# A change to a kernel

A Trainium2 kernel in raw Bass for eight cores. Each change is traced through the code before it is run; then its result is given, and at the end why.

## The inputs

The reference program's inputs, by name, type and shape, before any split over the cores:

~~~text
L0_attn_a_x: float32 [4, 512, 256]
L0_attn_a_qkv_w: float32 [16, 48]
L0_attn_a_conv_w0: float32 [8, 1, 3, 3]
L0_attn_a_conv_b0: float32 [8]
L0_attn_a_conv_w1: float32 [8, 1, 3, 3]
L0_attn_a_conv_b1: float32 [8]
L0_attn_a_proj_w: float32 [16, 16]
L0_attn_a_proj_b: float32 [16]
L0_attn_a_ln_w: float32 [16]
L0_attn_a_ln_b: float32 [16]
L0_attn_b_w_qkv: float32 [768, 256]
L0_attn_b_b_qkv: float32 [768]
L0_ffn_gate_W_packed: int32 [2048, 128]
L0_ffn_gate_scales: float32 [2048, 8]
L0_ffn_up_W_packed: int32 [2048, 128]
L0_ffn_up_scales: float32 [2048, 8]
L0_ffn_down_W_packed: int32 [256, 1024]
L0_ffn_down_scales: float32 [256, 64]
~~~

## The kernel

This version passes the check below. Parts that the changes do not touch are left out, as marked.

~~~python
from contextlib import ExitStack
import numpy as np
import concourse.bass as bass
from concourse import mybir
P = 128
CORES = 8
PAIR = 2
ROWS, D = 512, 256
RT = ROWS // P
OWN = ROWS // PAIR
QT = OWN // P
GRP = 32
OGRP = GRP // PAIR
KT = D // P
CH = 16
HCH = CH // 2
WIN = 8
HALVES = D // (WIN * CH)
WG = RT * HALVES
BLK = WIN * HCH
F = 2048
NCH = F // P
QB = 32
NH, HD = 16, 16
HG = P // HD
OW = 2 * HD + 1
CHUNK = 4
PR = 3
EPS = 1e-5
NEG = -1e30
X_EXP = 11
W_EXP = 12
I_EXP = -8
WB_EXP = 6
MAX_EXP = 8
MQK, MKQ = 2 * P, P // PAIR
C_ID = 0
C_MQK = C_ID + P
C_MKQ = C_MQK + MQK
C_COS = C_MKQ + MKQ
C_SIN = C_COS + ROWS
C_ALL = C_SIN + ROWS
QK_STRIP = {1: (0, 512), 0: (512, 256)}
KQ_STRIP = {3: (0, 64), 0: (64, 256), 1: (320, 192), 2: (512, 128)}
STRIPS = 640
PAD = MKQ
SIDE = PAD + STRIPS // 2
KEYS_OF = ({0: (0, P), 1: (1, 0)}, {0: (0, 2 * P), 1: (1, P), 2: (1, 2 * P), 3: (0, 0)})
PICKED = 4
MATRICES = ("gate", "up", "down")
QUARTERS = 4
PIECE = F // QUARTERS
PIECES = ((0, 0), (1, 0), (2, 0), (0, 1), (1, 1), (2, 1), (0, 2), (1, 2), (2, 2), (0, 3), (1, 3), (2, 3))
READY = {piece: n + 1 for n, piece in enumerate(PIECES)}
EARLY = 3
SIGNALS = """
# ... lines 57 to 74 left out
LASTING = """
x_taken x_rows_in attn_b_weights_in a_back0 a_back1 codes_in0 codes_in1 codes_in2 codes_decoded weight_f32_ready weight_hi_ready weight_lo_ready x_out_stored
""".split() + [f"scales_in{n}" for n in range(len(PIECES))]
def program(nc, x, x_rows, a_qkv_blocks, a_shifted_blocks, a_proj_blocks, a_taps, a_conv_bias, a_proj_w, a_rows,
# ... lines 79 to 82 left out
    ALU = mybir.AluOpType
    ACT = mybir.ActivationFunctionType
    AX = mybir.AxisListType
    ctx = ExitStack()
    with ctx:
        def sb(name, shape, dt=f32):
            return ctx.enter_context(nc.sbuf_tensor(name, shape, dt))
        s = {}
        for name in SIGNALS + LASTING:
            s[name] = ctx.enter_context(nc.semaphore(name))
# ... lines 93 to 112 left out
        wb_hi = sb("wb_hi", [P, KT, 5, NH * HD], f16)
        wb_lo = sb("wb_lo", [P, KT, 5, NH * HD], f16)
# ... lines 115 to 134 left out
        xh, xl = (row_memory[:, (6 + n) * ROWS:(7 + n) * ROWS].bitcast(f16).rearrange("p (k r) -> p k r", k=KT)
                  for n in range(2))
# ... lines 137 to 140 left out
        PRODUCTS = 2 * WG * WIN * WIN * HCH
        CODES_AT = PRODUCTS
        QKV_AT = CODES_AT + 3 * F + 3 * F // 4
        TEMPS_AT = QKV_AT + 2 * F
        arena = sb("arena", [P, TEMPS_AT + 3 * RT * D])
        arena_at = [0]
        def part(shape, dt=f32):
            n = int(np.prod(shape[1:]))
            size = n * mybir.dt.size(dt) // 4
            at = arena_at[0]
            arena_at[0] = at + size
            assert arena_at[0] <= TEMPS_AT + 3 * RT * D
            v = arena[0:shape[0], at:at + size]
            if dt != f32:
                v = v.bitcast(dt)
            names = "abcd"[:len(shape) - 1]
            if len(names) == 1:
                return v
            return v.rearrange(f"p ({' '.join(names)}) -> p {' '.join(names)}",
                               **{k: n for k, n in zip(names, shape[1:])})
        banks = ctx.enter_context(nc.psum_tensor("banks", [P, 8, 512], f32))
        def bank(i, n=1):
            return banks[:, i:i + n, :].rearrange("p a b -> p (a b)")
        def chain(eng, sem):
            count = [0]
            def link(ins):
                count[0] += 1
                ins.then_inc(sem, 1)
                eng.wait_ge(sem, count[0])
            return link
        def ln_gather(dve, link, tiles):
            for j in tiles:
                ins = nc.vector.bn_aggr(mv[:, j, :], stats[:, j, :])
            link(ins)
            here = slice(tiles[0], tiles[-1] + 1)
            nc.vector.tensor_scalar(veps[:, here], mv[:, here, 1], EPS, 2.0 ** (-2 * X_EXP), ALU.add, ALU.mult
                                    ).then_inc(s["var_ready"], 1)
        def ln_root(pool, tiles, n=0):
            pool.wait_ge(s["var_ready"], n + 1)
            here = slice(tiles[0], tiles[-1] + 1)
            nc.gpsimd.tensor_tensor(rstd[:, here], veps[:, here], half_neg[:, here], ALU.pow).then_inc(s["rstd_ready"], 1)
        def ln_apply(dve, src, tiles, n=0):
            dve.wait_ge(s["rstd_ready"], n + 1)
            for j in tiles:
                nc.vector.tensor_scalar(xn[:, j, :], src[:, j, :], mv[:, j, 0:1], rstd[:, j:j + 1],
                                        ALU.subtract, ALU.mult).then_inc(s["xn_ready"], 1)
        def keep_clock(o, count):
            for _ in range(count):
                nc.tensor.matmul(o, w_hi[0][:, F - P:F], w_hi[0][:, F - ROWS:F], start=True, stop=True)
        def turned_bank(n, kt):
            return bank((6, 4)[n] + kt)
        def transpose_rows(pe, columns, wait_products, parts):
            keep_clock(bank(0), wait_products)
            for n, tiles in enumerate(parts):
                for j in tiles:
                    pe.wait_ge(s["xn_ready"], j + 1)
                    for kt in range(KT):
                        ins = nc.tensor.transpose(turned_bank(n, kt)[:, j * P:(j + 1) * P], columns(xn[:, j, :], kt), ident)
                ins.then_inc(s["xt_ready"], 1)
                keep_clock(bank(0), 1)
# ... lines 201 to 217 left out
        R = 3
# ... lines 219 to 222 left out
        LAG = 2
# ... lines 224 to 242 left out
        def wb_piece(w, n):
            return w.rearrange("p k n -> p (k n)")[:, n * D * KT:(n + 1) * D * KT]
        wb_parts = [w[:].rearrange("p k w n -> p k (w n)") for w in (wb_hi, wb_lo)]
        def window_view(t, br, which=None):
            v = t[:, :, which, :] if which is not None else t.rearrange("p a b c -> p a (b c)")
            v = v.rearrange("p a (b c) -> p a b c", c=HCH)
            return v if br == 0 else v.rearrange("p a b c -> p b a c")
        def by_channel(br, g):
            if br:
                return tuple(qk_cols[:, w, g] for w in range(2))
            return tuple(qkv_rows[:, g, w, :].rearrange("p (c t) -> p c t", t=WIN) for w in range(2))
        def by_token(br, which):
            if br:
                return v_cols[:, :, which, :].rearrange("p a (t c) -> p t a c", c=HCH)
            return qkv_rows[:, :, 2 + which, :].rearrange("p g (t c) -> p g t c", c=HCH)
        BYTE_LOW = 0x0F0F0F0F
        FLOAT_BITS = -0x71FF7200
# ... lines 260 to 272 left out
        def decode_values(dve, n):
            m, c2 = PIECES[n]
            dve.wait_ge(s["codes_decoded"], n + 1)
            dve.wait_ge(s[f"scales_in{n}"], 16)
            if n >= 2:
                dve.wait_ge(s["weight_lo_ready"], n - 1)
            g = scale[m][:, c2 * PIECE:(c2 + 1) * PIECE].unsqueeze(1).broadcast_to([P, 2, PIECE])
            nc.vector.scalar_tensor_tensor(wf[n % 2][:].rearrange("p (e n) -> p e n", e=2), mag[n % 2][:],
                                           rpow2[:, m:m + 1], g, ALU.mult, ALU.mult
                                           ).then_inc(s["weight_f32_ready"], 1)
        def piece_of(w, n):
            m, c2 = PIECES[n]
            if m < 2:
                return w[m][:].rearrange("p (k f) -> p k f", k=KT)[:, :, c2 * PIECE:(c2 + 1) * PIECE]
            return w[m][:, 2 * c2 * PIECE:2 * (c2 + 1) * PIECE].rearrange("p (c e h) -> p e c h", e=2, h=D)
        def values_of(n):
            o = wf[n % 2][:].rearrange("p (e n) -> p e n", e=2)
            return o if PIECES[n][0] < 2 else o.rearrange("p e (c h) -> p e c h", h=D)
        def weight_hi(act, n):
            act.wait_ge(s["weight_f32_ready"], n + 1)
            nc.scalar.activation(piece_of(w_hi, n), values_of(n), ACT.Copy).then_inc(s["weight_hi_ready"], 1)
        def weight_lo(dve, n):
            dve.wait_ge(s["weight_hi_ready"], n + 1)
            nc.vector.tensor_tensor(piece_of(w_lo, n), values_of(n), piece_of(w_hi, n), ALU.subtract
                                    ).then_inc(s["weight_lo_ready"], 1)
        LATE_AT = dict(zip((0, 1, 3, 4, 5, 7, 8, 9, 11), range(EARLY, len(PIECES))))
        WB_AT, WB_PIECES = NCH - 6, 5
        HALVED = {0: (0, 1, 2, 3), 3: (2, 3)}
        def halved_by(stage, n):
            return sum(len(HALVED.get(t, ())) for t in range(stage)) + HALVED[stage].index(n) + 1
        def halve(dve, stage):
            for n in HALVED[stage]:
                dve.wait_ge(s["a_product"], WG * stage + 2 * n + 2)
                lower, upper = (prod[stage % 2][:, x * HCH // 2:(x + 1) * HCH // 2, 2 * n:2 * n + 2].rearrange(
                    "p c g b -> p c (g b)") for x in range(2))
                nc.vector.tensor_tensor(lower, lower, upper, ALU.add).then_inc(s["a_halved"], 1)
# ... lines 309 to 328 left out
        def add_attention(dve, n):
            dve.wait_ge(s["x_rows_in"], 16)
            dve.wait_ge(s[f"a_back{n}"], 16 * QT)
            for j in range(n * QT, (n + 1) * QT):
                nc.vector.tensor_tensor(X[:, j], X[:, j], a_back[:, j], ALU.add).then_inc(s["x_taken"], 1)
        def prepare():
            with nc.Block() as block:
                @block.sync
                def _(sp):
                    def load_scale(n):
                        m, c2 = PIECES[n]
                        cols = slice(c2 * PIECE, (c2 + 1) * PIECE)
                        sc = (gate_scale_t, up_scale_t, down_scale_t)[m]
                        sp.dma_start(scale[m][:, cols], sc[:, cols].unsqueeze(1).broadcast_to(
                            [D // QB, QB // 2, PIECE])).then_inc(s[f"scales_in{n}"], 16)
                    def attn_a(dst, src):
                        sp.dma_start(dst, src).then_inc(s["attn_a_weights_in"], 16)
# ... lines 346 to 383 left out
                @block.gpsimd
                def _(pool):
                    nc.gpsimd.memset(half_neg[:], -0.5).then_inc(s["constants_set"], 1)
                    nc.gpsimd.memset(zeros[:], 0.0).then_inc(s["constants_set"], 1)
                    nc.gpsimd.memset(ones[:], 1.0).then_inc(s["constants_set"], 1)
                    pool.wait_ge(s["constants_set"], 3)
                    for n in range(2):
                        pool.wait_ge(s["a_var_ready"], n + 1)
                        here = slice(n * QT, (n + 1) * QT)
                        nc.gpsimd.tensor_tensor(a_rstd[:, here], a_veps[:, here], half_neg[:, here], ALU.pow
                                                ).then_inc(s["a_rstd_ready"], 1)
                    pool.wait_ge(s["a_xt_ready"], 1)
                    pool.wait_ge(s["attn_a_weights_in"], 16 * 5)
                    xt3 = xna[:].rearrange("p j (t c) -> p (j t) c", c=CH)
                    nc.gpsimd.tensor_tensor(xt3, xt3, lb.unsqueeze(1).broadcast_to([P, RT * CH, CH]), ALU.add
                                            ).then_inc(s["a_xn_biased"], 1)
                @block.scalar
                def _(act):
# ... lines 402 to 412 left out
                    for kt in range(KT):
                        nc.scalar.copy(xta[:, kt, :], bank(6 + kt)).then_inc(s["a_xt_out"], 1)
                    for kt in range(KT):
                        nc.scalar.copy(xtp[:, :, kt].rearrange("p a (i r) -> p a i r", r=4),
# ... lines 417 to 565 left out
                def _(dve):
                    link = chain(dve, s["dve_chain"])
                    nc.vector.memset(w_hi[0][:, F - ROWS:F], 0.0).then_inc(s["clock_words_set"], 1)
                    def taps_of(br, tap):
                        return conv[:, br, tap, :].unsqueeze(1).broadcast_to([P, WIN, HCH])
# ... lines 571 to 601 left out
                    def scale_max_own():
                        dve.wait_ge(s["scale_max_turned"], 1)
                        link(nc.vector.tensor_reduce(smax_own[:], bank(4)[0:3, 0:P], AX.X, ALU.max))
                        nc.vector.tensor_scalar(smax_diag[:], ident[0:3, 0:3], smax_own[:, 0:1], None, ALU.mult
                                                ).then_inc(s["scale_max_spread"], 1)
                    def take_projected():
                        dve.wait_ge(s["conv_bias_projected"], 1)
                        nc.vector.tensor_tensor(pb_, pb_, bank(5)[:, 0:CH], ALU.add).then_inc(s["conv_bias_taken"], 1)
                        dve.wait_ge(s["scale_max_all"], 1)
                        nc.vector.tensor_scalar(gmax[:], bank(4)[:, P:P + 3], 1e-30, None, ALU.max
                                                ).then_inc(s["scale_max_taken"], 1)
# ... lines 613 to 626 left out
                    def scale_powers():
                        dve.wait_ge(s["scale_max_taken"], 1)
                        link(nc.vector.tensor_scalar(pow2[:].bitcast(i32), gmax[:].bitcast(i32), 0x7F800000, None,
                                                     ALU.bitwise_and))
                        link(nc.vector.reciprocal(rpow2[:], pow2[:]))
                        link(nc.vector.tensor_scalar(rpow2[:], rpow2[:], 2.0 ** (W_EXP + 14), None, ALU.mult))
                    def softmax(br):
                        s64 = score[br][:].rearrange("p g i j -> p (g i) j")
                        S = bank(br).rearrange("p (w j) -> p w j", j=WIN)
                        dve.wait_ge(s["a_summed"], 4 * (br + 1))
                        link(nc.vector.tensor_reduce(smx[br][:], S, AX.X, ALU.max))
                        nc.vector.tensor_tensor(s64, S, smx[br][:].unsqueeze(2).broadcast_to([P, WG * WIN, WIN]),
                                                ALU.subtract).then_inc(s["a_score_shifted"], 1)
                    def probabilities(br):
                        s64 = score[br][:].rearrange("p g i j -> p (g i) j")
                        r = rsum[br][:].rearrange("p g i -> p (g i)")
                        dve.wait_ge(s["a_exp_ready"], br + 1)
                        link(nc.vector.tensor_reduce(r, s64, AX.X, ALU.add))
                        link(nc.vector.reciprocal(r, r))
                        nc.vector.tensor_tensor(s64, s64, r.unsqueeze(2).broadcast_to([P, WG * WIN, WIN]), ALU.mult
                                                ).then_inc(s["a_prob_ready"], 1)
                        dve.wait_ge(s["a_prob_ready"], br + 1)
# ... lines 649 to 677 left out
                    TH = RT * CH // 2
                    full = [P, TH, CH]
                    def half_of(t, m):
                        return t[:, m * RT * D // 2:(m + 1) * RT * D // 2].rearrange("p (t c) -> p t c", c=CH)
# ... lines 682 to 722 left out
        def gate_bank(i):
            return bank((0, 1, 6)[i % 3])
        def up_bank(i):
            return bank((2, 3, 7)[i % 3])
        def feed_forward(last):
# ... lines 728 to 730 left out
            G = ROWS // rows
            NST = NCH // G
            per_bank = tiles // 2
            def down_tile(j):
                return bank(4 + j // per_bank)[:, j % per_bank * D:(j % per_bank + 1) * D]
            with nc.Block() as block:
                @block.sync
                def _(sp):
                    if not last:
                        sp.dma_start(wb32, b_qkv_t.rearrange("(k p) w n -> p k (w n)", p=P)
                                     ).then_inc(s["b_weights_f32_in"], 16)
                        sp.wait_ge(s["b_weights_f32_in"], 16)
                    if last:
                        sp.wait_ge(s["f_done"], tiles)
                        sp.dma_start(out.rearrange("(j p) w -> p j w", p=P), xn[:, 0:tiles]
                                     ).then_inc(s["x_out_stored"], 16)
                        sp.wait_ge(s["x_out_stored"], 16)
                @block.gpsimd
                def _(pool):
                    for n, these in enumerate(parts):
                        ln_root(pool, these, n)
                @block.scalar
                def _(act):
                    nc.scalar.activation(asked[:], half_neg[:, 0:1], ACT.Gelu_apprx_tanh
                                         ).then_inc(s["gelu_table_asked"], 1)
                    for n, these in enumerate(parts):
                        act.wait_ge(s["xt_ready"], n + 1)
                        cols = slice(these[0] * P, (these[-1] + 1) * P)
                        for kt in range(KT):
                            nc.scalar.copy(xh[:, kt, cols], turned_bank(n, kt)[:, cols]).then_inc(s["xt_evacuated"], 1)
                    def gelu(i):
                        act.wait_ge(s["gate_ready"], i + 1)
                        if i >= 2:
                            act.wait_ge(s["inter_ready"], i - 1)
                        nc.scalar.activation(gl[i % 2], gate_bank(i), ACT.Gelu_apprx_tanh, scale=c_ge[:, 0:1]
                                             ).then_inc(s["gelu_ready"], 1)
                    def inter_hi(i):
                        act.wait_ge(s["inter_ready"], i + 1)
                        if i >= R:
                            act.wait_ge(s["down_used"], i - R + 1)
                        nc.scalar.copy(ih[i % R], inter[i % R]).then_inc(s["inter_hi_ready"], 1)
                    for i in range(NST):
                        gelu(i)
# ... lines 774 to 845 left out
                def _(dve):
# ... lines 847 to 858 left out
                    for n, these in enumerate(parts):
                        cols = slice(these[0] * P, (these[-1] + 1) * P)
                        for kt in range(KT):
                            dve.wait_ge(s["xt_evacuated"], KT * n + kt + 1)
                            nc.vector.tensor_tensor(xl[:, kt, cols], turned_bank(n, kt)[:, cols], xh[:, kt, cols],
                                                    ALU.subtract).then_inc(s["xt_lo_ready"], 1)
                    def inter_lo(i):
                        dve.wait_ge(s["inter_hi_ready"], i + 1)
                        if i >= R:
                            dve.wait_ge(s["down_used"], i - R + 1)
                        nc.vector.tensor_tensor(il[i % R], inter[i % R], ih[i % R], ALU.subtract
                                                ).then_inc(s["inter_lo_ready"], 1)
# ... lines 871 to 905 left out
        ks = part([67, NH, ROWS], f16)
        va = part([P, RT, NH, OW + 1], f16)
        qf = part([P, 4, ROWS])
        rsin = part([P, 4, ROWS])
        rh = part([P, 4, ROWS], f16)
        rl = part([P, 4, ROWS], f16)
        def turn_bank(t, swap):
            return bank((0, 2, 6, 6)[t] + swap)
        def turn_of(t):
            return t // 2, 1 - t % 2
        def wide(which):
            return ROWS if which else OWN
        def by_core(v):
            return v.rearrange("p (o c k) -> p o c k", o=PAIR, k=OGRP)
        def in_order(v):
            return v.rearrange("p (c o k) -> p o c k", o=PAIR, k=OGRP)
        def own_rows(v):
            return v.rearrange("p (c o k) -> p o c k", o=PAIR, k=OGRP)[:, 0]
        vf = part([P, RT, NH, HD])
# ... lines 925 to 934 left out
        FILLED = {2: 4, 4: 2}
        LEAD = 4
        SHARED = 3
        PICK_ORDER = ((1, 0), (0, 0), (1, 1), (1, 2), (1, 3), (0, 2))
        def pick_bank(which, n):
            return bank(n) if which else bank(4 + n // 2)
        def max_bank(q):
            return bank(2) if q else bank(4)
        def score_base(n):
            return ring * (n % 2) if n < LEAD else 0
        def out_bank(c):
            return bank(6 + c % 2)[:, 0:QT * CHUNK * OW].rearrange("p (j n c) -> p j n c", j=QT, c=OW)
        def column_bank():
            return bank(4, 2)
        def attention_b():
            with nc.Block() as block:
                @block.sync
                def _(sp):
                    sp.dma_start(ks[64:67], ring_rows[0:3]).then_inc(s["b_max_row_in"], 16)
                    sp.dma_start(qs[64:65], ring_rows[3:4, :, 0:OWN]).then_inc(s["b_max_row_in"], 16)
                    def spill_out(t):
                        g, which = turn_of(t)
                        first = (PICKED, HG)[g]
                        rows = slice(HD * first % P, P)
                        for lo, src, ready in ((0, rh, "b_hi_ready"), (1, rl, "b_lo_ready")):
                            sp.wait_ge(s[ready], t + 1)
                            sp.dma_start(spill[which, first:HG * (g + 1), lo, :, 0:wide(which)],
                                         src[rows, t, 0:wide(which)]).then_inc(s[f"b_spilled{t}"], 16)
                    def stack(t):
                        g, which = turn_of(t)
                        heads = slice((PICKED, HG)[g], HG * (g + 1))
                        sp.wait_ge(s[f"b_spilled{t}"], 32)
                        stacked = s[f"b_stacked{g}"]
                        both = spill[which, heads, :, :, 0:wide(which)].rearrange("n l c r -> (l c) n r")
                        dst = (qs, ks)[which]
                        sp.dma_start(dst[0:2 * HD, heads, :], both).then_inc(stacked, 16)
                        if which:
                            sp.dma_start(dst[2 * HD:4 * HD, heads, :], both).then_inc(stacked, 16)
                        else:
                            for c, lo in ((2, 1), (3, 0)):
                                sp.dma_start(dst[HD * c:HD * c + HD, heads, :],
                                             spill[which, heads, lo, :, 0:wide(which)].rearrange("n c r -> c n r")
                                             ).then_inc(stacked, 16)
# ... lines 978 to 980 left out
                    stack(1)
                    def max_row(q):
                        max_in = s[f"b_max_in{q % 2}"]
                        if q >= 2:
                            sp.wait_ge(max_in, 32 * (q // 2))
                        for lo in range(2):
                            sp.wait_ge(s["b_max_lo"] if lo else s["b_max_hi"], q + 1)
                            sp.dma_start(qs[65 + lo:66 + lo, 2 * q:2 * q + 2, :].rearrange(
                                "o n (t r) -> o (n t) r", r=P), mxh[:, q % 2, lo, :]).then_inc(max_in, 16)
                    max_row(0)
                    spill_out(2)
                    max_row(1)
                    spill_out(3)
                    stack(2)
                    stack(3)
                    for q in range(2, NH // 2):
                        max_row(q)
                @block.gpsimd
                def _(pool):
                    ln_root(pool, range(RT))
                    nc.gpsimd.memset(va[:, :, :, 2 * HD:2 * HD + 1], 1.0).then_inc(s["b_heads_set"], 1)
                    nc.gpsimd.memset(padded[:, :, :, 0:PAD].rearrange("p n s c -> p (n s) c"), 0.0
                                     ).then_inc(s["b_pads_set"], 1)
                    pool.wait_ge(s["b_heads_set"], 1)
                    pool.wait_ge(s["b_pads_set"], 1)
                    for t in range(4):
                        if t == 2:
                            pool.wait_ge(s["b_vhi_ready"], 1)
                            nc.gpsimd.tensor_tensor(va[:, :, :, HD:2 * HD], vf, va[:, :, :, 0:HD], ALU.subtract
                                                    ).then_inc(s["b_vlo_ready"], 1)
                        w = wide(turn_of(t)[1])
                        pool.wait_ge(s["b_hi_ready"], t + 1)
                        nc.gpsimd.tensor_tensor(rl[:, t, 0:w], qf[:, t, 0:w], rh[:, t, 0:w], ALU.subtract
                                                ).then_inc(s["b_lo_ready"], 1)
                    for n in range(NH):
                        pool.wait_ge(s["b_phi_ready"], n + 1)
                        if n >= PR:
                            pool.wait_ge(s["b_av_done"], n - PR + 1)
                        mine = slice(0, 1 if n >= NH - SHARED else 2)
                        nc.gpsimd.tensor_tensor(pl[n % PR][:, mine], pt[n % PR][:, mine], ph[n % PR][:, mine], ALU.subtract
                                                ).then_inc(s["b_plo_ready"], 1)
                @block.scalar
                def _(act):
                    nc.scalar.activation(asked[:], half_neg[:, 0:1], ACT.Exp).then_inc(s["exp_table_asked"], 1)
                    act.wait_ge(s["xt_ready"], 1)
                    for kt in range(KT):
                        nc.scalar.copy(in_order(xh[:, kt, :]), by_core(bank(6 + kt))).then_inc(s["xt_evacuated"], 1)
                    def parts_hi(t):
                        w = wide(turn_of(t)[1])
                        act.wait_ge(s["b_rope_ready"], t + 1)
                        nc.scalar.copy(rh[:, t, 0:w], qf[:, t, 0:w]).then_inc(s["b_hi_ready"], 1)
                    def max_hi(q):
                        act.wait_ge(s["b_max_t_ready"], q + 1)
                        if q >= 2:
                            act.wait_ge(s[f"b_max_in{q % 2}"], 32 * (q // 2))
                        nc.scalar.activation(mxh[:, q % 2, 0, :], max_bank(q)[0:2 * QT, 0:P], ACT.Copy,
                                             scale=2.0 ** -MAX_EXP).then_inc(s["b_max_hi"], 1)
                    parts_hi(0)
                    parts_hi(1)
                    for k, (which, n) in enumerate(PICK_ORDER):
                        act.wait_ge(s["b_picked"], k + 1)
                        dst = ks[0:4 * HD, n] if which else qs[0:4 * HD, n:n + 2].rearrange("p n r -> p (n r)")
                        nc.scalar.copy(dst, pick_bank(which, n)[0:4 * HD]).then_inc(s["b_picked_out"], 1)
                    act.wait_ge(s["b_v_out"], 1)
                    act.wait_ge(s["b_heads_set"], 1)
                    nc.scalar.copy(va[:, :, :, 0:HD], vf).then_inc(s["b_vhi_ready"], 1)
                    max_hi(0)
                    def probabilities(n):
                        act.wait_ge(s["b_kq_ready"], n + 1)
                        if n >= PR:
                            act.wait_ge(s["b_plo_ready"], n - PR + 1)
                        nc.scalar.activation(pt[n % PR].rearrange("p s c -> p (s c)"), column_bank()[:, 0:STRIPS], ACT.Exp,
                                             scale=float(HD) ** -0.5).then_inc(s["b_exp_ready"], 1)
                    def probabilities_hi(n):
                        act.wait_ge(s["b_exp_ready"], n + 1)
                        if n >= PR:
                            act.wait_ge(s["b_av_done"], n - PR + 1)
                        nc.scalar.copy(ph[n % PR], pt[n % PR]).then_inc(s["b_phi_ready"], 1)
                    parts_hi(2)
                    probabilities(0)
                    probabilities_hi(0)
                    probabilities(1)
                    max_hi(1)
                    parts_hi(3)
                    probabilities_hi(1)
                    max_hi(2)
                    for n in range(2, steps):
                        if n < NH:
                            probabilities(n)
                            if n % 2 and (n + 1) // 2 + 1 < NH // 2:
                                max_hi((n + 1) // 2 + 1)
                            probabilities_hi(n)
                @block.tensor
                def _(pe):
                    transpose_rows(pe, lambda r, kt: r[:, kt * P:(kt + 1) * P], 8, [range(RT)])
                    def three(o, left, right, wait=False):
                        n = 0
                        for a, b_, ready in ((0, 0, "xt_evacuated"), (1, 0, None), (0, 1, "xt_lo_ready")):
                            for kt in range(KT):
                                if wait and ready:
                                    pe.wait_ge(s[ready], kt + 1)
                                ins = nc.tensor.matmul(o, left(a, kt), right(b_, kt),
                                                       start=n == 0, stop=n == 3 * KT - 1)
                                n += 1
                        return ins
                    def project(t, swaps=(0, 1)):
                        g, which = turn_of(t)
                        for swap in swaps:
                            three(turn_bank(t, swap)[:, 0:wide(which)],
                                  lambda a, kt: (wb_hi, wb_lo)[a][:, kt, 2 * which + swap, g * P:(g + 1) * P],
                                  lambda a, kt: (xh, xl)[a][:, kt, :] if which else own_rows((xh, xl)[a][:, kt, :]),
                                  wait=t == swap == 0).then_inc(s["b_qk_projected"], 1)
                    project(0)
                    project(1)
                    for j in range(RT):
                        ins = three(bank(6 + j // 2)[:, (j % 2) * D:(j % 2 + 1) * D],
                                    lambda a, kt: (xh, xl)[a][:, kt, j * P:(j + 1) * P],
                                    lambda a, kt: (wb_hi, wb_lo)[a][:, kt, 4, :])
                    ins.then_inc(s["b_v_ready"], 1)
                    for k, (which, n) in enumerate(PICK_ORDER):
                        pe.wait_ge(s["b_rope_sum"], 4 if which and n >= 2 else 2)
                        w = wide(which)
                        for m in range(1 if which else 2):
                            for lo, (src, ready) in enumerate(((rh, "b_hi_ready"), (rl, "b_lo_ready"))):
                                pe.wait_ge(s[ready], 1 if which else 2)
# ... lines 1106 to 1109 left out
                    def row_scores(n):
                        if n < PICKED:
                            pe.wait_ge(s["b_picked_out"], (3, 5, 6, 6)[n])
                        if n == PICKED:
                            pe.wait_ge(s["b_stacked0"], 16 * 5)
                        if n == HG:
                            pe.wait_ge(s["b_stacked1"], 16 * 5)
                        S = bank(score_base(n), ring)
                        for k, (t, (o, w)) in enumerate(QK_STRIP.items()):
                            if n >= 1 and (n >= LEAD or n % 2 == 0 or n == 3):
                                pe.wait_ge(s["b_max_taken"], QT * (n - 1 if n >= LEAD else n - 2) + k + 1)
                            nc.tensor.matmul(S[:, o:o + w], qs[0:65, n, t * P:(t + 1) * P], ks[0:65, n, 0:w],
                                             start=True, stop=False, skip_group_check=True)
                            nc.tensor.matmul(S[:, o + w - MQK:o + w], eye_bf, mask_qk,
                                             start=False, stop=True, skip_group_check=True
                                             ).then_inc(s["b_qk_ready"], 1)
                    def max_turn(q):
                        pe.wait_ge(s["b_max_taken"], 2 * QT * (q + 1))
                        if q >= 2:
                            pe.wait_ge(s["b_max_lo"], q)
                        nc.tensor.transpose(max_bank(q)[0:2 * QT, 0:P],
                                            nmax[:, 2 * QT * q:2 * QT * (q + 1)], ident
                                            ).then_inc(s["b_max_t_ready"], 1)
                    def column_scores(n):
                        if n:
                            pe.wait_ge(s["b_exp_ready"], n)
                        S = column_bank()
                        if n % 2 == 0:
                            pe.wait_ge(s[f"b_max_in{n // 2 % 2}"], 32 * (n // 4 + 1))
                        for t, (o, w) in KQ_STRIP.items():
                            nc.tensor.matmul(S[:, o:o + w], ks[0:67, n, t * P:(t + 1) * P],
                                             qs[0:67, n, t * MKQ:OWN], start=True, stop=False,
                                             skip_group_check=True)
                            ins = nc.tensor.matmul(S[:, o:o + MKQ], eye_bf, mask_kq,
                                                   start=False, stop=True, skip_group_check=True)
                        ins.then_inc(s["b_kq_ready"], 1)
                    def values(n):
                        if n == 0:
                            pe.wait_ge(s["b_rope_sum"], 8)
                            pe.wait_ge(s["b_pads_set"], 1)
                        if n % CHUNK == 0 and n >= 2 * CHUNK:
                            pe.wait_ge(s["b_o_read"], n // CHUNK - 1)
                        pe.wait_ge(s["b_plo_ready"], n + 1)
                        if n >= NH - SHARED:
                            pe.wait_ge(s["b_plo_shared"], n - (NH - SHARED) + 1)
                        for j in range(QT):
                            o = out_bank(n // CHUNK)[:, j, n % CHUNK]
                            for t, (side, at) in KEYS_OF[j].items():
                                for x, part_ in enumerate((ph_w, pl_w)):
                                    ins = nc.tensor.matmul(o, part_[n % PR][:, side, at:at + P], va[:, t, n, 0:OW],
                                                           start=t == 0 and x == 0,
                                                           stop=t == len(KEYS_OF[j]) - 1 and x == 1)
                        ins.then_inc(s["b_av_done"], 1)
                    pe.wait_ge(s["b_max_row_in"], 32)
                    row_scores(0)
                    row_scores(1)
                    pe.wait_ge(s["b_v_out"], 1)
                    project(2, (0,))
                    max_turn(0)
                    project(2, (1,))
                    row_scores(2)
                    row_scores(3)
                    column_scores(0)
                    pe.wait_ge(s["b_rope_sum"], 6)
                    project(3)
                    column_scores(1)
                    max_turn(1)
                    for n in range(steps):
                        if n == 0:
                            keep_clock(bank(3), 4)
                        if n in FILLED:
                            keep_clock(bank(3), FILLED[n])
                        if n % 2 == 0 and 2 <= n and n // 2 + 1 < NH // 2:
                            max_turn(n // 2 + 1)
                        if n % 2 and n + LEAD < NH:
                            row_scores(n + LEAD)
# ... lines 1186 to 1193 left out
                def _(dve):
                    link = chain(dve, s["dve_chain"])
                    ln_gather(dve, link, range(RT))
                    ln_apply(dve, X, range(RT))
                    for kt in range(KT):
                        dve.wait_ge(s["xt_evacuated"], kt + 1)
                        nc.vector.tensor_tensor(in_order(xl[:, kt, :]), by_core(bank(6 + kt)),
                                                in_order(xh[:, kt, :]), ALU.subtract
                                                ).then_inc(s["xt_lo_ready"], 1)
                    def rope(t):
                        g, which = turn_of(t)
                        w = wide(which)
                        for swap, (dst, table) in enumerate(((qf, cos_t), (rsin, sin_t))):
                            dve.wait_ge(s["b_qk_projected"], 2 * t + swap + 1)
                            o, src, tab = dst[:, t, 0:w], turn_bank(t, swap)[:, 0:w], table
                            if not which:
                                tab = own_rows(table)
                                o, src = (v.rearrange("p (c k) -> p c k", k=OGRP) for v in (o, src))
                            nc.vector.scalar_tensor_tensor(o, src, bqk[:, which, swap, g:g + 1], tab,
                                                           ALU.add, ALU.mult).then_inc(s["b_rope_sum"], 1)
                        dve.wait_ge(s["b_rope_sum"], 2 * t + 2)
                        nc.vector.tensor_tensor(qf[:, t, 0:w], qf[:, t, 0:w], rsin[:, t, 0:w], ALU.add
                                                ).then_inc(s["b_rope_ready"], 1)
                    def values_out():
                        dve.wait_ge(s["b_v_ready"], 1)
                        for j in range(RT):
                            ins = nc.vector.scalar_tensor_tensor(
                                vf[:, j],
                                bank(6 + j // 2)[:, (j % 2) * D:(j % 2 + 1) * D].rearrange(
                                    "p (n c) -> p n c", c=HD), 2.0 ** -(X_EXP + WB_EXP), bv[:], ALU.mult, ALU.add)
                        ins.then_inc(s["b_v_out"], 1)
                    rope(0)
                    rope(1)
                    values_out()
                    def maxima(n):
                        for k, (t, (o, w)) in enumerate(QK_STRIP.items()):
                            dve.wait_ge(s["b_qk_ready"], QT * n + k + 1)
                            nc.vector.tensor_reduce(nmax[:, QT * n + t:QT * n + t + 1],
                                                    bank(score_base(n), ring)[:, o:o + w], AX.X, ALU.max,
                                                    negate=True).then_inc(s["b_max_taken"], 1)
                    def max_lo(q):
                        dve.wait_ge(s["b_max_hi"], q + 1)
                        if q >= 2:
                            dve.wait_ge(s[f"b_max_in{q % 2}"], 32 * (q // 2))
                        nc.vector.scalar_tensor_tensor(mxh[:, q % 2, 1, :], max_bank(q)[0:2 * QT, 0:P], 2.0 ** -MAX_EXP,
                                                       mxh[:, q % 2, 0, :], ALU.mult, ALU.subtract
                                                       ).then_inc(s["b_max_lo"], 1)
                    def rows_out(c):
                        dve.wait_ge(s["b_av_done"], CHUNK * (c + 1))
                        T = out_bank(c)
                        link(nc.vector.reciprocal(rec[:], T[:, :, :, 2 * HD]))
                        both = T[:, :, :, 0:2 * HD].rearrange("p j n (x c) -> p (j n) c x", x=2)
                        nc.vector.tensor_reduce(osc[:].rearrange("p j n c -> p (j n) c"), both, AX.X, ALU.add
                                                ).then_inc(s["b_o_read"], 1)
                        dve.wait_ge(s["b_o_read"], c + 1)
                        link(nc.vector.tensor_tensor(osc[:], osc[:], rec[:].unsqueeze(3).broadcast_to([P, QT, CHUNK, HD]),
                                                     ALU.mult))
                        xo = X[:, 0:QT, c * CHUNK * HD:(c + 1) * CHUNK * HD].rearrange("p j (n c) -> p j n c", c=HD)
                        link(nc.vector.tensor_tensor(xo, xo, osc[:], ALU.add))
                    maxima(0)
                    maxima(1)
                    max_lo(0)
                    rope(2)
                    maxima(2)
                    maxima(3)
                    rope(3)
                    max_lo(1)
                    for n in range(steps):
                        if n + LEAD < NH:
                            maxima(n + LEAD)
                            if n % 2 and (n + 1) // 2 + 1 < NH // 2:
                                max_lo((n + 1) // 2 + 1)
                        if n in (CHUNK + 2, 2 * CHUNK + 2):
                            rows_out(n // CHUNK - 1)
                    rows_out(2)
                    for n in range(NH - SHARED, NH):
# ... lines 1270 to 1272 left out
                        nc.vector.tensor_tensor(pl[n % PR][:, mine], pt[n % PR][:, mine], ph[n % PR][:, mine],
                                                ALU.subtract).then_inc(s["b_plo_shared"], 1)
                    rows_out(3)
                    for j in range(QT):
# ... lines 1277 to 1301 left out
def head_picks():
    picks = np.zeros((P, PICKED, 2, 2, 4, HD), np.float16)
    d = np.arange(HD)
    for n in range(PICKED):
        for which, order in enumerate(((0, 1, 1, 0), (0, 1, 0, 1))):
            for c, lo in enumerate(order):
                picks[HD * n + d, n, which, lo, c, d] = 1
    return picks.reshape(P, -1)
def kernel(**inputs):
# ... lines 1311 to 1339 left out
    both = np.stack([bias[:, :, 0:2], np.roll(bias[:, :, 0:2], HD // 2, -1)])
# ... lines 1341 to 1345 left out
    def by_chunk(t):
        return t.T.reshape(-1, NCH // 2, P, 2).swapaxes(2, 3).reshape(-1, F)
    def by_pair(t, rows):
        return t.T.reshape(NCH // 2, rows, D).swapaxes(0, 1).reshape(rows, F)
    def low_bytes(t):
        t = np.ascontiguousarray(t.reshape(P, QUARTERS, 2, PIECE // 2).swapaxes(2, 3)).reshape(P, F)
        return np.ascontiguousarray(t.view(np.uint8).reshape(P, F, t.dtype.itemsize)[:, :, 0])
# ... lines 1353 to 1358 left out
    for core in range(CORES):
# ... lines 1360 to 1368 left out
    aps = [nc.dram_tensor(f"in_{n}", v.shape, mybir.dt.from_np(v.dtype), kind="ExternalInput").ap()
           for n, v in per_core[0].items()]
    scratch = nc.dram_tensor("scratch", (CH, ROWS * CH), mybir.dt.float32, kind="Internal").ap()
    spill = nc.dram_tensor("spill", (2, NH, 2, HD, ROWS), mybir.dt.float16, kind="Internal").ap()
    out = nc.dram_tensor("out_dram", (OWN, D), mybir.dt.float32, kind="ExternalOutput").ap()
# ... lines 1374 to 1380 left out
~~~

## The check

Each version is built for the chip and then run in the instruction-level simulator with its race detector on. The run must end, and the outputs must be finite and agree with the reference within bounds. A version can fail by a data race, a semaphore race, a deadlock, NaN or inf, wrong values, a read of memory that it has not written, or a refusal by the build. The simulator fills memory that was never written with NaN and refuses most reads of bytes that still belong to an earlier tile. The race detector takes semaphore waits and drains, with what follows from them, as order. Queue order serves between TensorE's matmuls and transposes, except in the row-tile case below; on another engine it does not order a compute instruction's write after an earlier compute instruction's read, whatever the distance. It also counts as data races, when nothing orders them, two engines on one PSUM bank and 32-partition quadrant, reads included; two matmuls from different row tiles of one tiling mode into one bank and quadrant; and two Pool instructions in which different Q7 cores both read or both write the same 16 partitions, the cores being counted from each operand's start partition. A wait on an engine's compute instruction covers its earlier compute instructions. Most reads of SBUF or PSUM bytes last written under another tensor's name are refused, padding included.

## Change 1, to the kernel above

~~~diff
--- before.py
+++ after.py
@@ -910,7 +910,9 @@
         rh = part([P, 4, ROWS], f16)
         rl = part([P, 4, ROWS], f16)
         def turn_bank(t, swap):
-            return bank((0, 2, 6, 6)[t] + swap)
+            if t == 3:
+                return bank(5)[:, swap * OWN:(swap + 1) * OWN]
+            return bank((0, 2, 6)[t] + swap)
         def turn_of(t):
             return t // 2, 1 - t % 2
         def wide(which):
@@ -987,11 +989,11 @@
                             sp.wait_ge(s["b_max_lo"] if lo else s["b_max_hi"], q + 1)
                             sp.dma_start(qs[65 + lo:66 + lo, 2 * q:2 * q + 2, :].rearrange(
                                 "o n (t r) -> o (n t) r", r=P), mxh[:, q % 2, lo, :]).then_inc(max_in, 16)
+                    spill_out(2)
                     max_row(0)
-                    spill_out(2)
-                    max_row(1)
                     spill_out(3)
                     stack(2)
+                    max_row(1)
                     stack(3)
                     for q in range(2, NH // 2):
                         max_row(q)
@@ -1004,15 +1006,15 @@
                     pool.wait_ge(s["b_heads_set"], 1)
                     pool.wait_ge(s["b_pads_set"], 1)
                     for t in range(4):
-                        if t == 2:
-                            pool.wait_ge(s["b_vhi_ready"], 1)
-                            nc.gpsimd.tensor_tensor(va[:, :, :, HD:2 * HD], vf, va[:, :, :, 0:HD], ALU.subtract
-                                                    ).then_inc(s["b_vlo_ready"], 1)
                         w = wide(turn_of(t)[1])
                         pool.wait_ge(s["b_hi_ready"], t + 1)
                         nc.gpsimd.tensor_tensor(rl[:, t, 0:w], qf[:, t, 0:w], rh[:, t, 0:w], ALU.subtract
                                                 ).then_inc(s["b_lo_ready"], 1)
                     for n in range(NH):
+                        if n == 1:
+                            pool.wait_ge(s["b_vhi_ready"], 1)
+                            nc.gpsimd.tensor_tensor(va[:, :, :, HD:2 * HD], vf, va[:, :, :, 0:HD], ALU.subtract
+                                                    ).then_inc(s["b_vlo_ready"], 1)
                         pool.wait_ge(s["b_phi_ready"], n + 1)
                         if n >= PR:
                             pool.wait_ge(s["b_av_done"], n - PR + 1)
@@ -1038,13 +1040,13 @@
                     parts_hi(0)
                     parts_hi(1)
                     for k, (which, n) in enumerate(PICK_ORDER):
+                        if k == len(PICK_ORDER) - 1:
+                            parts_hi(2)
                         act.wait_ge(s["b_picked"], k + 1)
                         dst = ks[0:4 * HD, n] if which else qs[0:4 * HD, n:n + 2].rearrange("p n r -> p (n r)")
                         nc.scalar.copy(dst, pick_bank(which, n)[0:4 * HD]).then_inc(s["b_picked_out"], 1)
-                    act.wait_ge(s["b_v_out"], 1)
-                    act.wait_ge(s["b_heads_set"], 1)
-                    nc.scalar.copy(va[:, :, :, 0:HD], vf).then_inc(s["b_vhi_ready"], 1)
                     max_hi(0)
+                    parts_hi(3)
                     def probabilities(n):
                         act.wait_ge(s["b_kq_ready"], n + 1)
                         if n >= PR:
@@ -1056,12 +1058,13 @@
                         if n >= PR:
                             act.wait_ge(s["b_av_done"], n - PR + 1)
                         nc.scalar.copy(ph[n % PR], pt[n % PR]).then_inc(s["b_phi_ready"], 1)
-                    parts_hi(2)
                     probabilities(0)
+                    max_hi(1)
                     probabilities_hi(0)
                     probabilities(1)
-                    max_hi(1)
-                    parts_hi(3)
+                    act.wait_ge(s["b_v_out"], 1)
+                    act.wait_ge(s["b_heads_set"], 1)
+                    nc.scalar.copy(va[:, :, :, 0:HD], vf).then_inc(s["b_vhi_ready"], 1)
                     probabilities_hi(1)
                     max_hi(2)
                     for n in range(2, steps):
@@ -1092,11 +1095,11 @@
                                   wait=t == swap == 0).then_inc(s["b_qk_projected"], 1)
                     project(0)
                     project(1)
-                    for j in range(RT):
-                        ins = three(bank(6 + j // 2)[:, (j % 2) * D:(j % 2 + 1) * D],
-                                    lambda a, kt: (xh, xl)[a][:, kt, j * P:(j + 1) * P],
-                                    lambda a, kt: (wb_hi, wb_lo)[a][:, kt, 4, :])
-                    ins.then_inc(s["b_v_ready"], 1)
+                    project(2)
+                    def project_values(j):
+                        three(bank(6 + j // 2)[:, (j % 2) * D:(j % 2 + 1) * D],
+                              lambda a, kt: (xh, xl)[a][:, kt, j * P:(j + 1) * P],
+                              lambda a, kt: (wb_hi, wb_lo)[a][:, kt, 4, :]).then_inc(s["b_v_ready"], 1)
                     for k, (which, n) in enumerate(PICK_ORDER):
                         pe.wait_ge(s["b_rope_sum"], 4 if which and n >= 2 else 2)
                         w = wide(which)
@@ -1145,7 +1148,8 @@
                         ins.then_inc(s["b_kq_ready"], 1)
                     def values(n):
                         if n == 0:
-                            pe.wait_ge(s["b_rope_sum"], 8)
+                            pe.wait_ge(s["b_v_out"], 1)
+                            pe.wait_ge(s["b_vlo_ready"], 1)
                             pe.wait_ge(s["b_pads_set"], 1)
                         if n % CHUNK == 0 and n >= 2 * CHUNK:
                             pe.wait_ge(s["b_o_read"], n // CHUNK - 1)
@@ -1163,20 +1167,23 @@
                     pe.wait_ge(s["b_max_row_in"], 32)
                     row_scores(0)
                     row_scores(1)
-                    pe.wait_ge(s["b_v_out"], 1)
-                    project(2, (0,))
+                    pe.wait_ge(s["b_picked_out"], len(PICK_ORDER))
+                    project(3)
                     max_turn(0)
-                    project(2, (1,))
                     row_scores(2)
                     row_scores(3)
+                    pe.wait_ge(s["b_rope_sum"], 6)
+                    for j in range(2):
+                        project_values(j)
+                    pe.wait_ge(s["b_rope_sum"], 8)
                     column_scores(0)
-                    pe.wait_ge(s["b_rope_sum"], 6)
-                    project(3)
+                    for j in range(2, RT):
+                        project_values(j)
+                    max_turn(1)
                     column_scores(1)
-                    max_turn(1)
                     for n in range(steps):
                         if n == 0:
-                            keep_clock(bank(3), 4)
+                            keep_clock(bank(3), 2)
                         if n in FILLED:
                             keep_clock(bank(3), FILLED[n])
                         if n % 2 == 0 and 2 <= n and n // 2 + 1 < NH // 2:
@@ -1200,7 +1207,7 @@
                         nc.vector.tensor_tensor(in_order(xl[:, kt, :]), by_core(bank(6 + kt)),
                                                 in_order(xh[:, kt, :]), ALU.subtract
                                                 ).then_inc(s["xt_lo_ready"], 1)
-                    def rope(t):
+                    def rope_sums(t):
                         g, which = turn_of(t)
                         w = wide(which)
                         for swap, (dst, table) in enumerate(((qf, cos_t), (rsin, sin_t))):
@@ -1211,20 +1218,23 @@
                                 o, src = (v.rearrange("p (c k) -> p c k", k=OGRP) for v in (o, src))
                             nc.vector.scalar_tensor_tensor(o, src, bqk[:, which, swap, g:g + 1], tab,
                                                            ALU.add, ALU.mult).then_inc(s["b_rope_sum"], 1)
+                    def rope_add(t):
+                        w = wide(turn_of(t)[1])
                         dve.wait_ge(s["b_rope_sum"], 2 * t + 2)
                         nc.vector.tensor_tensor(qf[:, t, 0:w], qf[:, t, 0:w], rsin[:, t, 0:w], ALU.add
                                                 ).then_inc(s["b_rope_ready"], 1)
-                    def values_out():
-                        dve.wait_ge(s["b_v_ready"], 1)
-                        for j in range(RT):
+                    def values_out(tiles):
+                        for j in tiles:
+                            dve.wait_ge(s["b_v_ready"], 2 * (j // 2) + 2)
                             ins = nc.vector.scalar_tensor_tensor(
                                 vf[:, j],
                                 bank(6 + j // 2)[:, (j % 2) * D:(j % 2 + 1) * D].rearrange(
                                     "p (n c) -> p n c", c=HD), 2.0 ** -(X_EXP + WB_EXP), bv[:], ALU.mult, ALU.add)
-                        ins.then_inc(s["b_v_out"], 1)
-                    rope(0)
-                    rope(1)
-                    values_out()
+                        if tiles[-1] == RT - 1:
+                            ins.then_inc(s["b_v_out"], 1)
+                    for t in range(3):
+                        rope_sums(t)
+                        rope_add(t)
                     def maxima(n):
                         for k, (t, (o, w)) in enumerate(QK_STRIP.items()):
                             dve.wait_ge(s["b_qk_ready"], QT * n + k + 1)
@@ -1252,12 +1262,15 @@
                         link(nc.vector.tensor_tensor(xo, xo, osc[:], ALU.add))
                     maxima(0)
                     maxima(1)
+                    dve.wait_ge(s["b_qk_projected"], 8)
+                    rope_sums(3)
                     max_lo(0)
-                    rope(2)
+                    rope_add(3)
                     maxima(2)
                     maxima(3)
-                    rope(3)
+                    values_out(range(2))
                     max_lo(1)
+                    values_out(range(2, RT))
                     for n in range(steps):
                         if n + LEAD < NH:
                             maxima(n + LEAD)
~~~

### Trace

1. Hunks in diff order.
 - `turn_bank`: t=3 moves from banks 6 and 7 to the two 256-column halves of bank 5.
 - SP: `spill_out(2)` goes ahead of `max_row(0)`, and `max_row(1)` goes after `stack(2)`.
 - Pool: the low half of `va` moves from t==2 to n==1 of the `pl` loop.
 - ACT picks: `parts_hi(2)` goes before the sixth pick copy, the `va` copy leaves, and `parts_hi(3)` follows `max_hi(0)`.
 - ACT probabilities: `max_hi(1)` follows `probabilities(0)`, and the `va` copy follows `probabilities(1)`.
 - PE: `project(2)` follows `project(1)`, and the value products become `project_values(j)`, each incrementing `b_v_ready`.
 - PE `values(0)`: waits on `b_v_out` and `b_vlo_ready` replace `b_rope_sum` 8.
 - PE order after the picks: new waits, `project(3)` early, value products in two pairs, `max_turn(1)` before `column_scores(1)`, and `keep_clock` cut from 4 to 2.
 - DVE: `rope` splits into `rope_sums` and `rope_add`, `values_out` takes tiles, and the order changes.

2. `turn_bank(3, swap)`. `turn_of(3)` is (1, 0), so `wide` is 256 and `[:, 0:wide(which)]` takes all of a half. Both halves share one bank. Could swap 1 destroy swap 0? Each `three` starts with `start=n == 0` and ends with `stop`, and swap 0 is complete by then. The Trainium skill's PSUM page says a first matmul clears status bits, not data. The finished half stays. DVE reading half 0 while PE fills half 1 would be a bank collision, but `dve.wait_ge(s["b_qk_projected"], 8)` stands before `rope_sums(3)`, and 8 is the increment of t=3, swap 1.

3. `project(2)` early writes banks 6 and 7, which held the transposed x. ACT reads them into `xh` and DVE into `xl`. `project(0)`, swap 0, waits for `xt_evacuated` 1, 2 and `xt_lo_ready` 1, 2. The second `xt_lo_ready` follows both DVE reads, so every reader is done.

4. Pick banks: keys use banks 0 to 3, queries (0,0) bank 4 and (0,2) bank 5. Banks 0 and 1 need `b_rope_sum` 2, banks 2 and 3 need 4; those waits remain. DVE reading banks 6 and 7 for `rope_sums(2)` meets no pick. Does `project(3)` overwrite bank 5 before its copy? `pe.wait_ge(s["b_picked_out"], len(PICK_ORDER))` needs 6, and the sixth copy is bank 5. This also covers bank 4 for `max_turn(0)`.

5. Can `parts_hi(2)` before the sixth copy block? It needs `b_rope_ready` 3, from `rope_add(2)`, which needs `b_qk_projected` 6 from `project(2)`, issued before any pick. The first five picks wait on `b_hi_ready` and `b_lo_ready` up to 2. Pool's t=0 and t=1 give the latter. No loop arises. `qf`, `rh` and `rl` are indexed by t, so advancing t=2 overwrites nothing.

6. First PE stretch: `row_scores(0)` needs `b_picked_out` 3 and `row_scores(1)` needs 5. `project(3)` needs 6. DVE runs `maxima(0)`, `maxima(1)`, then waits for 8. `max_turn(0)` needs `b_max_taken` 4, already given. ACT `max_hi(0)` and DVE `max_lo(0)` follow; `rope_add(3)` gives `b_rope_ready` 4 for `parts_hi(3)`. DVE does not need `row_scores(2)` until after `max_lo(0)`. While PE transposes into bank 4 or ACT reads it, DVE reads only bank 5.

7. Value products: bank 6 for j=0, 1 and bank 7 for j=2, 3. The old contents are t=2 projections; `pe.wait_ge(s["b_rope_sum"], 6)` closes both banks. `values_out` waits `2 * (j // 2) + 2`: 2 for j=0, 1 and 4 for j=2, 3. With one increment per product, 2 means bank 6 is finished before DVE reads it, and of these two banks PE may meanwhile write bank 7 only. Four increments suffice for the last wait.

8. `column_scores(0)` writes banks 4 and 5. Bank 5 was read by `rope_sums(3)`, whose second sum is increment 8; PE waits for 8 just before. Bank 4 was read by `max_hi(0)` and `max_lo(0)`; `column_scores(0)` waits `b_max_in0` 32, met after `max_row(0)` waited for both `b_max_hi` and `b_max_lo`. These are closed transitively.

9. SP: does `spill_out(2)` ahead of `max_row(0)` make a cycle with PE? It needs `b_hi_ready` 3 and `b_lo_ready` 3. The former precedes the sixth pick copy; the latter comes from Pool's t=2, which no longer waits for values. Then `max_row(0)` needs step 6. `spill_out(3)` needs `parts_hi(3)` and Pool's t=3. `stack(2)` needs its own two spill DMAs, 32. `max_row(1)` needs `b_max_hi` 2 and `b_max_lo` 2. Lines before `stack(1)` are left out but unchanged.

10. Second stretch as a chain. PE gives `b_kq_ready` 1, then j=2, 3, then `max_turn(1)` at `b_max_taken` 8, from `maxima(2)` and `maxima(3)`. DVE's `values_out(range(2))` stands between and needs only the earlier `b_v_ready` 2. `max_turn(1)` writes bank 2, whose reader was `maxima(3)`. Here `ring` is not printed; 768 columns fit two banks, and `score_base` with its callers is unchanged. ACT does `probabilities(0)` (1), then `max_hi(1)` (`b_max_t_ready` 2). `column_scores(1)` needs `b_exp_ready` 1. DVE's `max_lo(1)` follows, then `values_out` of 2, 3 and `b_v_out`. All advances without the PE loop.

11. `va`: ACT waits `b_v_out` 1, whose increment is on j=3 and covers earlier DVE writes of `vf`. ACT fills columns 0:16; Pool waits `b_vhi_ready` and fills 16:32. Pool's memset of column 32 is covered by the retained `b_heads_set` wait. Pool reads `vf` after ACT's wait for DVE, so that write is ordered as well. `vf` is a separate `part`; no printed line places another tensor over it.

12. Does Pool at n==1 stall a needed thing? `plo` 0 is issued first. The `va` copy waits behind `probabilities(1)`, which needs `column_scores(1)`, issued before the PE loop. `probabilities_hi(1)` comes after the copy and needs no Pool result, since 1 < PR. So `b_vlo_ready` arrives, and `values(0)` can wait on it wherever the omitted loop lines place it.

13. Removed `b_rope_sum` 8 in `values(0)` protected banks 6 and 7 from t=3, now in bank 5. The new tenants are value products, read by `values_out`; `b_v_out` closes them for `out_bank` 0 and 1. The explicit `b_vlo_ready` replaces the old reliance on `plo` 1 coming after the low half; needed, because `plo` 1 now comes first.

14. Loop entry: `keep_clock(bank(3), 2)` writes bank 3 after `max_turn(1)` waited for 8 maxima, so its last reader is done. In a middle trip, n=2, `max_turn(2)` waits 12 maxima and `b_max_lo` 2; unchanged. `column_scores(2)` needs `b_exp_ready` 2 and `b_max_in1` 32, both reachable by steps 9 and 10. At the last trips nothing changes: `b_stacked1` still sums five DMAs, 80.

15. Operands: bank halves are legal 256-column fp32 outputs, Pool's moved subtract touches only SBUF, and DVE's scalar-tensor operation has one PSUM tensor input. `own_rows` reads of `xh` and `xl` come after `xt_lo_ready` 2. No new name lacks a writer.

16. Weighing: no fault was found. The riskiest access is bank 5, shared in turn by the sixth pick, `project(3)`, `rope_sums(3)` and `column_scores(0)`; it is closed by the waits for 6 picks, 8 projections and 8 rope sums. What remains is the omitted loop lines, which the change leaves alone. The forecast is that the version passes.

Verdict before the run: it passes the check (chance of passing: 91 in 100).

### Result

The version passed the check. It also gave the right result on a Trainium2 chip.

## Why change 1 passed

A near version failed with a data race:

~~~text
PsumBankConflict: PSUM bank conflict (core 0): DVE READ(banks) and the earlier PE WRITE(banks) both use PSUM bank 5, partitions 0-31, and nothing orders them: the earlier instruction is PE instruction #720 and engine DVE is only synchronized with PE instructions through #714.
Prior Instruction I-2114 :  PE Matmult out=[dt.float32@banks_set+2816:[[4096, 128], [1, 256]]] in=[dt.float16@row_memory_set+7680:[[8192, 128], [32, 16], [1, 16]], dt.float16@wb_hi_set+1664:[[2560, 128], [1, 128]]] start_tensor_calc=False stop_tensor_calc=True tile_size=(128, 128) tile_position=(0, 0)  update:S[b_qk_projected]++1
[cut]
~~~

From that version to this one:

~~~diff
--- before.py
+++ after.py
@@ -1174,9 +1174,10 @@
                     row_scores(3)
                     pe.wait_ge(s["b_rope_sum"], 6)
-                    for j in range(3):
+                    for j in range(2):
                         project_values(j)
                     pe.wait_ge(s["b_rope_sum"], 8)
                     column_scores(0)
-                    project_values(3)
+                    for j in range(2, RT):
+                        project_values(j)
                     max_turn(1)
                     column_scores(1)
@@ -1225,5 +1226,5 @@
                     def values_out(tiles):
                         for j in tiles:
-                            dve.wait_ge(s["b_v_ready"], j + 1)
+                            dve.wait_ge(s["b_v_ready"], 2 * (j // 2) + 2)
                             ins = nc.vector.scalar_tensor_tensor(
                                 vf[:, j],
@@ -1262,4 +1263,5 @@
                     maxima(0)
                     maxima(1)
+                    dve.wait_ge(s["b_qk_projected"], 8)
                     rope_sums(3)
                     max_lo(0)
@@ -1267,7 +1269,7 @@
                     maxima(2)
                     maxima(3)
-                    values_out(range(3))
+                    values_out(range(2))
                     max_lo(1)
-                    values_out(range(3, RT))
+                    values_out(range(2, RT))
                     for n in range(steps):
                         if n + LEAD < NH:
~~~

The change could most easily have broken at PSUM bank 5. `turn_bank(3, swap)` now puts both projections of t=3 into halves of that one bank, while DVE waits per swap: `dve.wait_ge(s["b_qk_projected"], 2 * t + swap + 1)` is 7 for the first half. The line that keeps it right is `dve.wait_ge(s["b_qk_projected"], 8)` before `rope_sums(3)`: PE finishes both halves before DVE reads either.

The near version lacks that line. Its message names a PE write at `banks_set+2816`, that is 5 × 512 + 256, swap 1's half. #720 updates `b_qk_projected` and has `stop_tensor_calc=True`, so it is swap 1's last matmul. DVE was synchronized only through #714, six matmuls (3·KT) earlier: the end of swap 0, count 7.

The rule comes from the message and the check, and the Trainium skill's PSUM page agrees: two engines on one bank and quadrant collide even at disjoint columns.

The value products met the same danger. `2 * (j // 2) + 2`, with products issued in pairs, lets DVE read bank 6 or 7 only when both of its tiles are written. The near version's `j + 1` would likely have conflicted there too (not run).

The trace in hindsight. The forecast was right. Step 2 decided it: it asked whether DVE could read half 0 while PE fills half 1, and closed this with the wait for 8. Step 7 closed the same question for banks 6 and 7 with the counts 2 and 4. Step 9 left open the lines before `stack(1)`, step 10 the unprinted `ring`, and step 12 the omitted part of the PE loop. The simulator pass settles these for the simulator, and the separate chip run gave the right result.

To carry over. When two matmul outputs that had a PSUM bank each are packed into one bank, check that the reader on another engine waits for the last write to that bank, not only for the half it reads, or that the write of the other half waits for the read.
